# A change to a kernel

A Trainium2 kernel in raw Bass. Each change is traced through the code before it is run; then its result is given, and at the end why.

## The inputs

From the reference program:

~~~python
kernel_name = 'mk_flamingo_gated_d2_seqx_r4_f5c8e8'
~~~

The reference program's inputs, by name, type and shape:

~~~text
x: float32 [4, 512, 256]
ctx_1024: float32 [4, 512, 256]
mask_BxS2_bk1: bool [4, 512]
mask_SxS2_fk1: float32 [512, 512]
g_xattn: float32 [2]
g_ffn: float32 [2]
L0_xattn_relative_bias: float32 [1, 16, 512, 512]
L0_xattn_Wq: float32 [256, 256]
L0_xattn_bq: float32 [256]
L0_xattn_Wk: float32 [256, 256]
L0_xattn_bk: float32 [256]
L0_xattn_Wv: float32 [256, 256]
L0_xattn_bv: float32 [256]
L0_xattn_Wo: float32 [256, 256]
L0_xattn_bo: float32 [256]
L0_ffn_Wp1: float32 [256, 128]
L0_ffn_bp1: float32 [128]
L0_ffn_Wp2: float32 [128, 8]
L0_ffn_bp2: float32 [8]
L0_ffn_W1: float32 [8, 256, 512]
L0_ffn_b1: float32 [8, 512]
L0_ffn_W2: float32 [8, 512, 256]
L0_ffn_b2: float32 [8, 256]
L0_ffn_Wo: float32 [256, 256]
L0_ffn_bo: float32 [256]
L1_xattn_Wq: float32 [256, 256]
L1_xattn_bq: float32 [256]
L1_xattn_Wk: float32 [256, 256]
L1_xattn_bk: float32 [256]
L1_xattn_Wv: float32 [256, 256]
L1_xattn_bv: float32 [256]
L1_xattn_Wo: float32 [256, 256]
L1_xattn_bo: float32 [256]
L1_ffn_gate_w: float32 [8, 256]
L1_ffn_experts_gate_up: float32 [8, 704, 256]
L1_ffn_experts_down: float32 [8, 256, 352]
L1_ffn_shared_gate_w: float32 [704, 256]
L1_ffn_shared_up_w: float32 [704, 256]
L1_ffn_shared_down_w: float32 [256, 704]
L1_ffn_shared_expert_gate_w: float32 [1, 256]
~~~

## The kernel

This version passes the check below. Parts that the changes do not touch are left out, as marked.

~~~python
from contextlib import ExitStack
import concourse.bass as bass
from concourse import mybir
ALU = mybir.AluOpType
ACT = mybir.ActivationFunctionType
F32 = mybir.dt.float32
F32R = mybir.dt.float32r
U32 = mybir.dt.uint32
U8 = mybir.dt.uint8
I32 = mybir.dt.int32
P = 128
HP = P // 2
B, S, D = 4, 512, 256
H, DH = 16, 16
N = B * S
DC = D // P
TT = N // P
# ... lines 18 to 21 left out
HG = 4
# ... lines 23 to 31 left out
PARTS = 8
# ... lines 33 to 48 left out
def load_context(eng, w, a, ld, b):
    eng.dma_start(w.cT[:, :, b * S:(b + 1) * S],
                  a["ctxT"].rearrange("(c p) n -> p c n", p=P)[:, :, b * S:(b + 1) * S]).then_inc(ld.ctx[b], 16)
def load_rest(eng, sb, w, a, ld):
    L = "L0_xattn_"
# ... lines 54 to 65 left out
    eng.dma_start(w.bv[:, :], a[L + "bv"].partition_broadcast(P)).then_inc(ld.v, 16)
# ... lines 67 to 70 left out
def load_bias(eng, at, bias_dram, hg, j):
    slot = (hg * HG + j) % BIAS_SLOTS
    src = bias_dram.rearrange("h (p t) k -> h p t k", p=P)
    eng.dma_start(at.bias[slot], src[hg * HG + j]).then_inc(at.bias_loaded[slot], 16)
def load_operand(eng, at, dram, per_head_bias, which, hg, b, batches=1):
    dst = at.ks if which else at.qs
    parts = dram.qk[which].rearrange("(g j h) d s n -> g h d s j n", j=HG // 2, h=2)
    for row, part, times in RUNS[which]:
        row += 1 if per_head_bias and row == KS else 0
        for half in range(2):
            src = parts[hg, half, :, :, :, b * S:(b + batches) * S]
            if part is None:
# ... lines 83 to 85 left out
            for i in range(times):
                first = half * HP + row + i
                rows = slice(first, first + (2 * DH if part is None else (DH - 1) * times + 1), times)
                eng.dma_start(dst[rows, :, b % 2:b % 2 + batches, :].rearrange("p j b t -> p j (b t)").bitcast(F32),
                              src.bitcast(F32)).then_inc(at.qk_loaded[b % 2], 16)
def load_keymask(eng, at, dram, b, batches=1):
    src = dram.keymask[b:b + batches, :].rearrange("b t -> (b t)").unsqueeze(0).unsqueeze(1)
    for half in range(2):
        eng.dma_start(at.ks[half * HP + KS:half * HP + KS + 1, :, b % 2:b % 2 + batches, :].rearrange(
            "p j b t -> p j (b t)").bitcast(F32), src.to_broadcast([1, HG // 2, batches * S]).bitcast(F32)
                      ).then_inc(at.qk_loaded[b % 2], 16)
def load_qk(eng, at, dram, per_head_bias, hg, b):
    for which in range(2):
        load_operand(eng, at, dram, per_head_bias, which, hg, b)
    if per_head_bias:
        load_keymask(eng, at, dram, b)
def projection_phase(nc, sem, sb, w, at, a, dram, ld, tag):
    mask_kept, mask_stored = sem(tag + "mask_kept"), sem(tag + "mask_stored")
    consts, gates_ready, q_scaled = sem(tag + "consts"), sem(tag + "gates_ready"), sem(tag + "q_scaled")
    stats_done, mv_done, var_ready = sem(tag + "stats_done"), sem(tag + "mv_done"), sem(tag + "var_ready")
# ... lines 106 to 122 stand in the diff
    def part(n, i):
        return sb.parts[:, home[n // 2], i, n % 2, :]
    def store(eng, g, i):
        which, mo, b = place(2 * g)
        rows = dram.qk[which, mo * H // 2:(mo + 1) * H // 2, :, i, b * S:(b + 2) * S].rearrange("h d n -> (h d) n")
        eng.dma_start(rows.bitcast(F32), sb.parts[:, home[g], i, :, :].rearrange("p b t -> p (b t)").bitcast(F32)
                      ).then_inc(stored[g], 16)
# ... lines 130 to 139 stand in the diff
            load_rest(sp, sb, w, a, ld)
            sp.wait_ge(mask_kept, 1)
            sp.dma_start(dram.keymask.bitcast(F32), w.mf[:, :].bitcast(F32)).then_inc(mask_stored, 16)
            store_low(sp, 0)
            store_low(sp, 1)
            load_bias(sp, at, a["bias"], 0, 0)
            sp.wait_ge(mask_stored, 16)
            load_keymask(sp, at, dram, 0, 2)
            sp.wait_ge(stored[0], 32)
            load_operand(sp, at, dram, True, 1, 0, 0, 2)
            for j in range(1, HG - 1):
                load_bias(sp, at, a["bias"], 0, j)
            sp.wait_ge(consts, 3)
            store_low(sp, 4)
            sp.wait_ge(stored[4], 32)
            load_operand(sp, at, dram, True, 0, 0, 0, 2)
            store_low(sp, 5)
            load_bias(sp, at, a["bias"], 0, HG - 1)
            store_low(sp, KEY_LATE[0])
            sp.wait_ge(ld.o, 32)
        @block.gpsimd
        def _(pool):
# ... lines 162 to 173 left out
            nc.gpsimd.memset(at.vq[:, :, :, :, DH:DH + 1], 1.0).then_inc(consts, 1)
# ... lines 175 to 193 stand in the diff
                for c in range(DC):
# ... lines 195 to 201 left out
            def project(n):
                which, mo, b = place(n)
                if which == 0:
                    pe.wait_ge(xT_kept, b + 1)
# ... lines 206 to 209 left out
                src = w.cT if which else sb.xT
# ... lines 211 to 223 left out
            turn(2)
# ... lines 225 to 232 stand in the diff
            act.dma_start(w.bqk[:, 1, :], a["L0_xattn_bk"]).then_inc(ld.bk, 16)
# ... lines 234 to 237 left out
            def head(n):
                which, mo, b = place(n)
                act.wait_ge(proj_done, n + 1)
                if n == 2 * LAST:
# ... lines 242 to 250 stand in the diff
                nc.scalar.activation(sb.std[:, rows], sb.rstd[:, rows], ACT.Sqrt).then_inc(std_ready, 1)
            def keep_x(g):
                act.wait_ge(turned, g + 1)
                nc.scalar.activation(sb.xT[:, :, g * S:(g + 1) * S],
                                     sb.ps[:, 4 + 2 * (g % 2):6 + 2 * (g % 2), :], ACT.Copy).then_inc(xT_kept, 1)
            act.wait_ge(ld.bk, 16)
# ... lines 257 to 263 stand in the diff
            for n in range(5, NK):
                head(n)
            keep_x(0)
# ... lines 267 to 284 stand in the diff
        @block.vector
        def _(dve):
            def cut_parts(n):
                which, mo, b = place(n)
                dve.wait_ge(head_done, n + 1)
                if n == 2 * LAST:
# ... lines 291 to 301 stand in the diff
                    nc.vector.bn_stats(sb.stats[:, t, :], sb.x[:, t, :]).then_inc(stats_done, 1)
            def variance(i):
# ... lines 304 to 308 left out
                nc.vector.tensor_scalar(sb.rstd[:, rows], sb.mv[:, rows, 1], EPS, None, ALU.add).then_inc(var_ready, 1)
# ... lines 310 to 341 left out
            normalise(2)
# ... lines 343 to 355 stand in the diff
    qk_loaded, bias_loaded = at.qk_loaded, at.bias_loaded
# ... lines 357 to 364 left out
    out_kept = sem(tag + "out_kept")
# ... lines 366 to 371 stand in the diff
        for hg in range(GROUPS):
# ... lines 373 to 386 left out
    for n in range(HEADS):
        act_upto[n] = sum(len(act_tiles(i)) for i in range(n + 1))
# ... lines 389 to 402 left out
    for n in range(HEADS):
        ring_tiles(between(n)[0])
        if n % HG == 0 and n >= 2 * HG:
            ring_out()
# ... lines 407 to 412 stand in the diff
        return AHEAD + 4 * n + (2 if n else 0)
    def slot(b, j):
        return j + HG * (b % 2) if j < HG - 1 else j
    with nc.Block() as block:
        @block.sync
        def _(sp):
            def zero_slots(hg):
                sp.wait_ge(at.zeros_ready, 2)
                rows = slice(hg * SLOT_TILES // GROUPS, (hg + 1) * SLOT_TILES // GROUPS)
                dst = dram.xs.rearrange("(r p) d -> p r d", p=P)[:, rows, :]
                sp.dma_start(dst[:, :, 0:D], sb.zeros[:, :].unsqueeze(1).to_broadcast([P, SLOT_TILES // GROUPS, D])
                             ).then_inc(zeroed, 16)
                sp.dma_start(dst[:, :, D:DW], sb.spare[:, rows, :].bitcast(F32)).then_inc(zeroed, 16)
            def next_bias(hg, j):
# ... lines 427 to 429 left out
                load_bias(sp, at, bias_dram, hg + 1, j)
            if at.store_late is not None:
                at.store_late(sp)
            def body(hg, first, last):
                for b in range(at.loaded_ahead if first else 1, B):
                    sp.wait_ge(scores_done, (hg * 4 + b) * 16 + 16)
                    for stored in at.stored_early if first and b == 2 else ():
                        sp.wait_ge(*stored)
                    load_qk(sp, at, dram, per_head_bias, hg, b)
                    if per_head_bias and b == 1 and not (first or last):
                        next_bias(hg, 0)
# ... lines 441 to 446 stand in the diff
                if not last:
                    sp.wait_ge(scores_done, (hg * 4 + 4) * 16 + 16)
                    load_qk(sp, at, dram, per_head_bias, hg + 1, 0)
# ... lines 450 to 453 left out
        def _(pe):
            pe.nop().then_inc(scores_done, 32)
            def scores(u):
                for n, k in order[u:u + 2]:
                    hg, b, j = n // M, n % M // HG, n % HG
                    place = tile_place[at_order[n, k]]
                    loads = hg * 2 + b // 2 + 1 - (b % 2 if at.joint_load else 0)
# ... lines 461 to 464 left out
                    rows = slice(j % 2 * HP, j % 2 * HP + KEPT)
# ... lines 466 to 472 stand in the diff
                    if kt % 2 == 0:
# ... lines 474 to 482 left out
            def values(hg, b, kt):
                if kt == 0:
                    pe.wait_ge(exp_first, hg * B + b + 1)
# ... lines 486 to 491 stand in the diff
                    pair = at.pT[:, slot(b, j), kt // 2 * 2:kt // 2 * 2 + 2, :].rearrange(
# ... lines 493 to 497 left out
            def turn_out(hg, b):
# ... lines 499 to 503 left out
                                               sb.ident[:, :])
# ... lines 505 to 510 stand in the diff
                    u = tiles_issued(hg * M + m)
                    if not (first and b == 0):
                        values(*before(hg, b), j)
                    early, late = between(hg * M + m)
                    for i in range(0, early, 2) if u < len(order) else ():
# ... lines 516 to 524 stand in the diff
                        values(hg, B - 1, kt)
                    turn_out(hg, B - 1)
            groups(pe, body)
        @block.vector
        def _(dve):
            dve.nop().then_inc(biased, 2)
            dve.nop().then_inc(out_done, 1)
            def add_bias(u):
                n, k = order[u]
                hg, b, j = n // M, n % M // HG, n % HG
                bias = hg * HG + j if per_head_bias else 0
                if per_head_bias and b == 0 and k == 0:
                    dve.wait_ge(bias_loaded[bias % BIAS_SLOTS], (bias // BIAS_SLOTS + 1) * 16)
# ... lines 538 to 540 left out
                nc.vector.tensor_tensor_reduce(
                    at.s[n % 4][:, k, :], sb.ps[:, ring_bank(tile_place[u]), :], at.bias[bias % BIAS_SLOTS][:, k, :],
                    -1.0, 3.0e38, ALU.add, ALU.min, at.nmax[:, n % 4, k:k + 1]).then_inc(biased, 1)
# ... lines 544 to 549 left out
            def normalise(hg, b):
                dve.wait_ge(sums_ready, hg * B + b + 1)
                dst = sb.tok[:, b * QT:(b + 1) * QT, 0:D].rearrange("p t (g f) -> p g t f", g=GROUPS)
                nc.vector.tensor_tensor(
# ... lines 554 to 561 stand in the diff
                    u = tiles_issued(hg * M + m)
                    early, late = between(hg * M + m)
                    for i in range(early) if u < len(order) else ():
                        add_bias(u + i)
                    if j == 0 and not (first and b < 2):
                        invert_sums(*before(*before(hg, b)))
# ... lines 568 to 573 stand in the diff
                    invert_sums(hg, B - 1)
                    normalise(hg, B - 1)
            groups(dve, body)
        @block.scalar
        def _(act):
# ... lines 579 to 581 left out
            def subtract_max(n):
                for k in act_tiles(n):
                    act.wait_ge(biased, at_order[n, k] + 1 + 2)
                    s = at.s[n % 4][:, k, :]
                    nc.scalar.activation(s, s, ACT.Identity, bias=at.nmax[:, n % 4, k:k + 1],
# ... lines 587 to 596 left out
                                         sb.ps[:, 2:4, cols], ACT.Exp).then_inc(done, 1)
            def keep_out(hg, b):
# ... lines 599 to 612 stand in the diff
                        subtract_max(1)
                    if j == HG - 1:
# ... lines 615 to 624 left out
        def _(pool):
# ... lines 626 to 628 left out
            def subtract_max(n, k):
                pool.wait_ge(biased, at_order[n, k] + 1 + 2)
                s = at.s[n % 4][:, k, :]
                nc.gpsimd.tensor_scalar(s, s, -1.0, at.nmax[:, n % 4, k:k + 1],
# ... lines 633 to 638 stand in the diff
                    src[:, bass.ds(hg, 1), :, :].rearrange("p g t (j d) -> p (g t) j d", j=HG)).then_inc(v_ready, 1)
            for n, k in pool_tiles(0):
                subtract_max(n, k)
            def body(hg, first, last):
# ... lines 643 to 650 left out
def output_phase(nc, sem, sb, w, tag, args, m):
# ... lines 652 to 655 left out
    norm_done, turned, xT_kept = sem(tag + "norm_done"), sem(tag + "turned"), sem(tag + "xT_kept")
# ... lines 657 to 662 left out
    with nc.Block() as block:
        @block.sync
        def _(sp):
# ... lines 666 to 668 left out
        def _(pe):
# ... lines 670 to 679 left out
            def turn_normed(g):
                pe.wait_ge(norm_done, B * (g + 1))
                if g >= 2:
                    pe.wait_ge(xT_kept, g - 1)
# ... lines 684 to 697 left out
            def gate_logits(g):
                pe.wait_ge(xT_kept, g + 1)
# ... lines 700 to 733 left out
        def _(pool):
            nc.gpsimd.memset(m.gw[:, :, E1 + 1:GW], 0.0).then_inc(gw_padded, 1)
            for g in range(QT):
                xs = tile_of(sb.x, g)
                nc.gpsimd.tensor_tensor(xs, xs, w.bo[:, :].unsqueeze(1).to_broadcast([P, B, D]),
                                        ALU.add).then_inc(bias_added, 1)
        @block.scalar
        def _(act):
# ... lines 742 to 750 left out
            def keep_normed(g):
                act.wait_ge(turned, g + 1)
                nc.scalar.activation(turned_tile_of(g), banks(g), ACT.Copy).then_inc(xT_kept, 1)
# ... lines 754 to 768 left out
        def _(dve):
            def add(g):
                dve.wait_ge(bias_added, g + 1)
                for v in range(2):
                    dve.wait_ge(proj_done, 2 * g + v + 1)
                    xs = tile_of(sb.x, g)[:, 2 * v:2 * v + 2, :]
                    nc.vector.scalar_tensor_tensor(xs, sb.ps[:, 4 + 2 * (g % 2) + v, :].rearrange("p (a d) -> p a d", a=2), w.gate, xs,
                                                   ALU.mult, ALU.add).then_inc(added, 1)
            def statistics(g):
# ... lines 778 to 785 left out
                nc.vector.tensor_scalar(sb.rstd[:, B * g:B * (g + 1)], sb.mv[:, B * g:B * (g + 1), 1], EPS, None,
                                        ALU.add).then_inc(var_ready, 1)
# ... lines 788 to 796 left out
            for g in range(QT):
                add(g)
# ... lines 799 to 802 left out
def middle_phase(nc, sem, sb, w, at, a, dram, f, ld, stored, cleared, tag):
# ... lines 804 to 813 left out
    d_done, down_kept, v_copied = sem(tag + "d_done"), sem(tag + "down_kept"), sem(tag + "v_copied")
    hid_scaled, hid_added, consts = sem(tag + "hid_scaled"), sem(tag + "hid_added"), sem(tag + "consts")
    head_done, low_done = sem(tag + "head_done"), sem(tag + "low_done")
# ... lines 817 to 822 left out
        after = [key[2 * b], key[2 * b + 1]] + (query[b - 1] if b else []) + (query[b] if b == B - 1 else [])
# ... lines 824 to 829 left out
    d_release = [(v_copied, use[1] + 1) if use[0] == "v" else (down_kept, DC * use[1] + use[2] + 1)
# ... lines 831 to 837 left out
    def part_rows(use, part):
        which, b, mo = use
        rows = dram.qk[1 if which == "k" else 0, mo * H // 2:(mo + 1) * H // 2, :, part, b * S:(b + 1) * S]
# ... lines 841 to 844 left out
    with nc.Block() as block:
        @block.sync
        def _(sp):
# ... lines 848 to 852 left out
            L = "L1_xattn_"
            sp.dma_start(w.v[:, :, :], a[L + "Wv"].rearrange("(c p) n -> p c n", p=P)).then_inc(ld.v, 16)
            sp.dma_start(w.bv[:, :], a[L + "bv"].partition_broadcast(P)).then_inc(ld.v, 16)
            for b in range(B):
                sp.dma_start(w.cT[:, :, b * S:(b + 1) * S],
# ... lines 858 to 868 left out
            def store(m):
                sp.wait_ge(low_done, m + 1)
                sp.dma_start(part_rows(cuts[m], 1), sb.parts[:, m % PARTS, 1, :].bitcast(F32)
                             ).then_inc(stored[m % PARTS], 16)
# ... lines 873 to 880 left out
            sp.dma_start(at.bias[0], a["mask"].rearrange("(p t) k -> p t k", p=P)).then_inc(ld.mask, 16)
            load_expert(2)
            for m in range(2):
                store(m)
            load_expert(3)
            for m in range(2, len(cuts)):
                for b in range(2):
                    if m == cuts.index(query[b][0]) + 4:
                        for use in (key[2 * b], query[b][0]):
                            k = cuts.index(use)
                            sp.wait_ge(stored[k % PARTS], 32 * (k // PARTS + 1))
                        load_qk(sp, at, dram, False, 0, b)
                store(m)
            sp.wait_ge(ld.o, 32)
        @block.gpsimd
        def _(pool):
            for b in range(B):
                xs = tiles_of(sb.x, b)
                nc.gpsimd.tensor_tensor(xs, xs, w.bo[:, :].unsqueeze(1).to_broadcast([P, QT, D]),
                                        ALU.add).then_inc(bias_added, 1)
# ... lines 901 to 905 left out
            nc.gpsimd.iota(sb.spare[:, :, :], pattern=[[P, SLOT_TILES], [0, DW - D]], base=2 * N,
                           channel_multiplier=1).then_inc(at.zeros_ready, 1)
            pool.wait_ge(ffn_scaled, 1)
            for v in range(TT // 2):
                pool.wait_ge(norm_done, QT * (v // 2 + 1))
                xs, hs = sb.x[:, 2 * v:2 * v + 2, :], f.gh[:, v % 2, :, :]
                nc.gpsimd.tensor_tensor(xs, xs, f.bo[:, :].unsqueeze(1).to_broadcast([P, 2, D]),
                                        ALU.add).then_inc(hid_added, 1)
# ... lines 914 to 918 left out
                nc.gpsimd.tensor_tensor(xs, xs, hs, ALU.add).then_inc(hid_added, 1)
        @block.tensor
        def _(pe):
# ... lines 922 to 979 left out
            def project(use):
# ... lines 981 to 988 left out
                src = w.cT if which == "k" else sb.xT
# ... lines 990 to 994 left out
            def values(v):
# ... lines 996 to 998 left out
                for i in range(2):
                    t = 2 * v + i
                    for c in range(DC):
                        last = nc.tensor.matmul(sb.ps[:, d_bank(("v", v)), i * D:(i + 1) * D],
                                                w.cT[:, c, t * P:(t + 1) * P], w.v[:, c, :],
# ... lines 1004 to 1065 left out
        def _(act):
# ... lines 1067 to 1074 left out
            def route_gelu(b):
                act.wait_ge(r1_done, b + 1)
                nc.scalar.activation(f.r1[:, b:b + 1], sb.ps[:, 0, 0:1], ACT.Gelu, bias=f.bp1[:, 0:1]).then_inc(r1_kept, 1)
            def gelu(b, mo):
# ... lines 1079 to 1081 left out
                nc.scalar.activation(f.h[:, b % 2, mo, :], sb.ps[:, u_bank(ups[b][mo]), :], ACT.Gelu,
                                     bias=f.b1[:, b % 2, mo:mo + 1]).then_inc(gelu_done, 1)
            def head(use):
                m = cuts.index(use)
                act.wait_ge(u_done, u_order.index(use) + 1)
                if m >= PARTS:
                    act.wait_ge(stored[m % PARTS], 32 * (m // PARTS))
                nc.scalar.activation(sb.parts[:, m % PARTS, 0, :], sb.ps[:, u_bank(use), :], ACT.Identity,
                                     bias=bias_of(use)).then_inc(head_done, 1)
                act.wait_ge(head_done, m + 1)
                act.dma_start(part_rows(use, 0), sb.parts[:, m % PARTS, 0, :].bitcast(F32)).then_inc(stored[m % PARTS], 16)
# ... lines 1093 to 1129 left out
        def _(dve):
            def add_attention(b):
                dve.wait_ge(bias_added, b + 1)
                for v in range(2):
                    dve.wait_ge(o_done, 2 * b + v + 1)
                    xs = sb.x[:, QT * b + 2 * v:QT * b + 2 * v + 2, :].rearrange("p a d -> p (a d)")
                    nc.vector.scalar_tensor_tensor(xs, sb.ps[:, 2 + v, :], w.gate, xs,
                                                   ALU.mult, ALU.add).then_inc(added, 1)
            def add_ffn(b):
                for v in range(2):
# ... lines 1140 to 1142 left out
                    nc.vector.scalar_tensor_tensor(xs, sb.ps[:, 2 + v, :], f.gate03, xs,
                                                   ALU.mult, ALU.add).then_inc(added, 1)
            def statistics(k):
# ... lines 1146 to 1154 left out
                nc.vector.tensor_scalar(sb.rstd[:, QT * b:QT * (b + 1)], sb.mv[:, QT * b:QT * (b + 1), 1], EPS, None,
                                        ALU.add).then_inc(var_ready, 1)
# ... lines 1157 to 1167 left out
            def choose(b):
                dve.wait_ge(r2_done, b + 1)
                nc.vector.tensor_tensor(f.logits[:, b, :], sb.ps[0:1, 1, 0:E0], f.bp2[:, :], ALU.add).then_inc(logits_kept, 1)
# ... lines 1171 to 1174 left out
            def keep_v(v):
                dve.wait_ge(d_done, d_order.index(("v", v)) + 1)
                nc.vector.tensor_tensor(
                    sb.v[:, 2 * v:2 * v + 2, :], sb.ps[:, d_bank(("v", v)), :].rearrange("p (a d) -> p a d", a=2),
                    w.bv[:, :].unsqueeze(1).to_broadcast([P, 2, D]), ALU.add).then_inc(v_copied, 1)
            def keep_down(b):
                for mo in range(DC):
# ... lines 1182 to 1184 left out
                    nc.vector.tensor_scalar(f.rT[:, mo, :], sb.ps[:, d_bank(("down", b, mo)), :],
                                            f.b2[:, b % 2, mo:mo + 1], None, ALU.add).then_inc(down_kept, 1)
            def cut_parts(use):
                m = cuts.index(use)
                dve.wait_ge(head_done, m + 1)
                if m >= PARTS:
                    dve.wait_ge(stored[m % PARTS], 32 * (m // PARTS))
                nc.vector.scalar_tensor_tensor(sb.parts[:, m % PARTS, 1, :], sb.ps[:, u_bank(use), :], bias_of(use),
                                               sb.parts[:, m % PARTS, 0, :], ALU.add, ALU.subtract).then_inc(low_done, 1)
# ... lines 1194 to 1248 left out
def mixture_phase(nc, sem, sb, m, args, scr, zeroed, out):
# ... lines 1250 to 1263 left out
    xT_kept = sem("xT_kept")
# ... lines 1265 to 1295 left out
    with nc.Block() as block:
        @block.sync
        def _(sp):
# ... lines 1299 to 1329 left out
        def _(pool):
# ... lines 1331 to 1351 left out
            pool.wait_ge(zeroed, 16 * 2 * (H // HG))
# ... lines 1353 to 1378 left out
            def body(it, first, last):
                for u in range(step_tiles(last)):
# ... lines 1381 to 1383 left out
                    elif not first:
# ... lines 1385 to 1389 left out
            for b in range(B):
                pool.wait_ge(y_loaded[b], 16 * 2)
                rows = slice(QT * b, QT * (b + 1))
                nc.gpsimd.tensor_tensor(m.yg[1][:, rows, :], m.yg[0][:, rows, 0:D], m.yg[1][:, rows, :],
                                        ALU.add).then_inc(y_summed, 1)
        @block.tensor
        def _(pe):
# ... lines 1397 to 1438 left out
            def turn_x(it, u):
                pe.wait_ge(xg_loaded[u % 4], (it + (u // 4 + 1)) * 16)
                pe.wait_ge(xT_kept, it * 4 + (u + 1))
# ... lines 1442 to 1445 left out
            def up(it, u, e):
                pe.wait_ge(xT_kept, it * 4 + (u + 2))
# ... lines 1448 to 1479 left out
            def body(it, first, last):
                earlier = None if first else expert_of(it - 1, 3)
                for u in range(step_tiles(last)):
                    expert = expert_of(it, u)
                    if not (first and u == 0):
# ... lines 1485 to 1488 left out
                    if not (first and u == 0):
# ... lines 1490 to 1504 left out
        def _(act):
            act.nop().then_inc(xT_kept, 1)
# ... lines 1507 to 1520 left out
            def keep_x(it, u):
                act.wait_ge(x_turned, it * 4 + (u + 1 + 4))
                act.wait_ge(up_done, it * 4 + (u + 1))
                nc.scalar.activation(m.xgT[:, u % 2, :, :].rearrange("p c s -> p (c s)"), sb.ps[:, 4, 0:D],
                                     ACT.Copy).then_inc(xT_kept, 1)
# ... lines 1526 to 1535 left out
            def body(it, first, last):
                for u in range(step_tiles(last)):
                    if not (first and u == 0):
# ... lines 1539 to 1547 left out
        def _(dve):
# ... lines 1549 to 1555 left out
            def by_expert(col):
                return col.to_broadcast([P, TT, E])
            def gating():
# ... lines 1559 to 1569 left out
                link(nc.vector.tensor_reduce(m.sum[:, :], m.e[:, :, :], mybir.AxisListType.X, ALU.add))
                link(nc.vector.reciprocal(m.rsum[:, :], m.sum[:, :]))
                link(nc.vector.tensor_tensor(m.e[:, :, :], m.e[:, :, :], by_expert(m.rsum[:, :].unsqueeze(2)), ALU.mult))
# ... lines 1573 to 1580 left out
                iota = m.count[:, 0:E].unsqueeze(1).to_broadcast([P, TT, E])
# ... lines 1582 to 1584 left out
                nc.vector.tensor_tensor(m.hot[:, 2, :, :], m.hot[:, 0, :, :], m.hot[:, 1, :, :], ALU.add).then_inc(hot_ready, 1)
                shared_product(0, 0, 1)
                for c in range(2):
                    link(nc.vector.tensor_tensor(m.sel[:, :, :], m.hot[:, c, :, :], m.e[:, :, :], ALU.mult))
                    link(nc.vector.tensor_reduce(m.w[:, c, :], m.sel[:, :, :], mybir.AxisListType.X, ALU.add))
                dve.wait_ge(shared_gate, 1)
                link(nc.vector.tensor_scalar(m.sw[:, :], m.sw[:, :], 1.0, 3.0e38, ALU.add, ALU.min))
                link(nc.vector.reciprocal(m.w[:, 2, :], m.sw[:, :]))
                link(nc.vector.tensor_scalar(m.w[:, :, :], m.w[:, :, :], m.gate, None, ALU.mult))
            def slots():
# ... lines 1595 to 1598 left out
                for e in range(E):
                    last = nc.vector.tensor_tensor_scan(m.upto[:, :, e], m.tri[:, 1, 0:TT], m.total[:, :, e], 0.0,
                                                        ALU.mult, ALU.add)
                link(last)
                link(nc.vector.tensor_scalar(m.edge[:, :], m.count[:, 0:TT], float(P), None, ALU.mult))
                link(nc.vector.tensor_tensor(m.above[:, :, :], m.upto[:, TT - 1, :].unsqueeze(2).to_broadcast([P, E, TT]),
                                             m.edge[:, :].unsqueeze(1).to_broadcast([P, E, TT]), ALU.is_gt))
                link(nc.vector.tensor_reduce(m.tiles[:, :], m.above[:, :, :], mybir.AxisListType.X, ALU.add))
                link(nc.vector.tensor_tensor_scan(m.ends[:, :], m.tri[:, 1, 0:E], m.tiles[:, :], 0.0, ALU.mult, ALU.add))
# ... lines 1608 to 1610 left out
                link(nc.vector.tensor_tensor(m.upto[:, :, :], m.upto[:, :, :], before, ALU.add))
                link(nc.vector.tensor_tensor(m.upto[:, :, :], m.upto[:, :, :],
                                             m.starts[:, :].unsqueeze(1).to_broadcast(tile), ALU.add))
                shared_product(0, 0, 2)
                for c in range(2):
                    link(nc.vector.tensor_tensor(m.sel[:, :, :], m.hot[:, c, :, :], m.upto[:, :, :], ALU.mult))
                    link(nc.vector.tensor_reduce(m.slotf[:, c, :], m.sel[:, :, :], mybir.AxisListType.X, ALU.add))
                link(nc.vector.tensor_copy(m.slot[:, :, :], m.slotf[:, :, :]))
                link(nc.vector.tensor_tensor(m.past[:, :, :], m.count[:, :].unsqueeze(2).to_broadcast([P, ST, E]),
                                             m.ends[:, :].unsqueeze(1).to_broadcast([P, ST, E]), ALU.is_ge))
                link(nc.vector.tensor_reduce(m.tile_f[:, :], m.past[:, :, :], mybir.AxisListType.X, ALU.add))
# ... lines 1622 to 1636 left out
            def shared_add(half, b):
                for q in range(QT):
                    t = b * QT + q
                    dve.wait_ge(s_down, half * TT + t + 1)
                    nc.vector.scalar_tensor_tensor(sb.x[:, t, :], sb.ps[:, down_bank(half, b, q), 0:D], m.w[:, 2, t:t + 1],
                                                   sb.x[:, t, :], ALU.mult, ALU.add).then_inc(x_added, 1)
            def expert_add(b):
# ... lines 1644 to 1646 left out
                nc.vector.tensor_tensor(sb.x[:, rows, :], sb.x[:, rows, :], m.yg[1][:, rows, :],
                                        ALU.add).then_inc(y_added, 1)
# ... lines 1649 to 1666 left out
            def body(it, first, last):
                for u in range(step_tiles(last)):
# ... lines 1669 to 1671 left out
                    elif not first:
# ... lines 1673 to 1688 left out
def build(nc, a, out):
    ctx = ExitStack()
    with ctx:
        names = [0]
        layer_sems, used = [ctx.enter_context(ExitStack())], []
        def sem(name):
            used.append(layer_sems[0].enter_context(nc.semaphore(name)))
            return used[-1]
        def buffers(stack):
            def made(name, shape, dt):
                names[0] += 1
                return stack.enter_context(nc.sbuf_tensor(f"{name}_{names[0]}", shape, dt))
            return made
        def dram(name, shape, dt):
            return nc.dram_tensor(name, shape, dt, kind="Internal").ap()
        sb, buf = Names(), buffers(ctx)
        sb.x = buf("x", [P, TT, D], F32)
        sb.tok = buf("tok", [P, TT, DW], F32)
        sb.xT = buf("xT", [P, DC, N], F32)
        sb.ident = buf("ident", [P, P], F32)
        sb.stats = buf("stats", [P, TT, 6], F32)
        sb.mv = buf("mv", [P, TT, 2], F32)
        sb.std = buf("std", [P, TT], F32)
        sb.rstd = buf("rstd", [P, TT], F32)
        sb.gates = buf("gates", [P, 4], F32)
        sb.rawg = buf("rawg", [P, 4], F32)
        sb.gate03 = buf("gate03", [P, 1], F32)
        sb.warm = buf("warm", [P, 2], F32)
        sb.zeros = buf("zeros", [P, D], F32)
        sb.spare = buf("spare", [P, SLOT_TILES, DW - D], I32)
        sb.ps = ctx.enter_context(nc.psum_tensor("ps", [P, 8, 512], F32))
        aw = Names()
        aw.o = buf("o", [P, DC, D], F32)
        aw.bo = buf("bo", [P, D], F32)
        scratch = Names()
        scratch.keymask = dram("keymask_scratch", [B, S], F32R)
        scratch.xs = dram("slots_in", [SLOT_TILES * P, DW], F32)
        scratch.ys = dram("slots_out", [2 * N + SLOT_TILES * P, D], F32)
        scratch.qk = [dram(f"qk_scratch{i}", [2, H, DH, 2, N], F32R) for i in range(2)]
        def input_loads(layer):
            ld, made = Names(), lambda name: ctx.enter_context(nc.semaphore(f"L{layer}_{name}_loaded"))
            ld.k, ld.bk, ld.v, ld.q, ld.o, ld.mask, ld.gates = [made(s) for s in ("k", "bk", "v", "q", "o", "mask", "gates")]
            ld.x, ld.ctx = [made(f"x{b}") for b in range(B)], [made(f"ctx{b}") for b in range(B)]
            return ld
        def attention_buffers(layer, at, made):
            sb.v = made("v", [P, TT, D], F32)
            bias = made("bias", [P, HG if layer == 0 else 1, QT, S], F32)
            at.bias = [bias[:, i, :, :] for i in range(HG if layer == 0 else 1)]
            at.qs = made("qs", [P, HG // 2, 2, S], F32R)
            at.ks = made("ks", [P, HG // 2, 2, S], F32R)
# ... lines 1739 to 1754 stand in the diff
        ld = input_loads(0)
        for layer in range(2):
            if layer == 0:
                at.qk_loaded = [sem(f"qk_loaded{i}") for i in range(2)]
            at.bias_loaded = [sem(f"bias_loaded{j}") for j in range(BIAS_SLOTS if layer == 0 else 0)]
            dr = Names()
            dr.qk, dr.keymask, dr.xs = scratch.qk[layer], scratch.keymask, scratch.xs
            if layer == 0:
                projection_phase(nc, sem, sb, aw, at, a, dr, ld, "p0_")
            pm.close()
            with ExitStack() as am:
# ... lines 1766 to 1772 left out
                at.oT = buf("oT", [P, S], F32)
# ... lines 1774 to 1780 stand in the diff
                attention_buffers(1, at, buffers(mem))
                projection_buffers(1, buffers(pm))
                ld = input_loads(1)
            aw.gate = sb.gates[:, layer:layer + 1]
            with ExitStack() as fm:
                if layer == 0:
# ... lines 1787 to 1807 left out
                    stored = [ctx.enter_context(nc.semaphore(f"L1_stored{i}")) for i in range(PARTS)]
# ... lines 1809 to 1811 left out
                    layer_sems[0] = ctx.enter_context(ExitStack())
# ... lines 1813 to 1819 stand in the diff
                    m.gw = buf("gw", [P, DC, GW], F32)
# ... lines 1821 to 1824 left out
                    m.sum = buf("sum", [P, TT], F32)
# ... lines 1826 to 1865 left out
                    output_phase(nc, sem, sb, aw, "o1_", a, m)
                    mixture_phase(nc, sem, sb, m, a, scratch, zeroed, out)
def load_gate(sp, m, a, router_loaded):
    sp.dma_start(m.gw[:, :, 0:E1 + 1], a["gate_w"].rearrange("(c p) e -> p c e", p=P)).then_inc(router_loaded, 16)
    for half in range(2):
# ... lines 1871 to 1877 left out
    for chunk, row, h, src, n in SHARED_ROWS[half]:
        sp.dma_start(m.sdn[row:row + n, half, chunk, :], a["down"][E1 + h, src:src + n, :]
                     ).then_inc(m.half_loaded[half], 16)
def kernel(**inputs):
# ... lines 1882 to 1891 left out
    laid = {
        "x": i["x"],
        "ctxT": i["ctx_1024"].reshape(N, D).T,
        "keymask": i["mask_BxS2_bk1"].view(_np.uint32),
        "mask": i["mask_SxS2_fk1"],
        "bias": i["L0_xattn_relative_bias"][0],
# ... lines 1898 to 1922 left out
~~~

## The check

Each version is built for the chip and then run in the instruction-level simulator with its race detector on. The run must end, and the outputs must be finite and agree with the reference within bounds. A version can fail by a data race, a semaphore race, a deadlock, NaN or inf, wrong values, a read of memory that it has not written, or a refusal by the build. The simulator fills memory that was never written with NaN and refuses most reads of bytes that still belong to an earlier tile.

## Change 1, to the kernel above

~~~diff
--- before.py
+++ after.py
@@ -106,17 +106,16 @@
     std_ready, rstd_ready = sem(tag + "std_ready"), sem(tag + "rstd_ready")
     norm_done, turned, xT_kept = sem(tag + "norm_done"), sem(tag + "turned"), sem(tag + "xT_kept")
     proj_done, head_done, low_done = sem(tag + "proj_done"), sem(tag + "head_done"), sem(tag + "low_done")
-    v_done, v_copied = sem(tag + "v_done"), sem(tag + "v_copied")
     NK = DC * B
     NT = 2 * NK
-    NV = TT // 2
     KEY_EARLY, KEY_LATE, QUERY_EARLY, QUERY_LATE = (0, 1), (2, 3), (4, 5), (6, 7)
     FIRST, LAST = KEY_EARLY[0], QUERY_LATE[-1]
     home = {g: i for i, g in enumerate(KEY_EARLY[1:] + QUERY_EARLY + KEY_LATE + QUERY_LATE)}
     home[FIRST] = home[LAST]
     stored = [sem(tag + f"stored{g}") for g in range(NT // 2)]
-    at.loaded_ahead, at.joint_load = 2, True
-    at.stored_early = [(stored[g], 32) for g in KEY_EARLY + QUERY_EARLY]
+    at.loaded_ahead, at.joint_load, at.first_late_v = 2, True, 0
+    at.stored_first = [(stored[g], 32) for g in (KEY_EARLY[1], QUERY_EARLY[0])]
+    at.stored_early = [(stored[g], 32) for g in KEY_EARLY + QUERY_EARLY + KEY_LATE[:1]]
     at.stored_late = [(stored[g], 32) for g in KEY_LATE + QUERY_LATE]
     def place(n):
         return 1 if n < NK else 0, n % NK // B, n % B
@@ -130,10 +129,16 @@
     def store_low(sp, g):
         sp.wait_ge(low_done, 2 * g + 2)
         store(sp, g, 1)
+    def store_head(act, g):
+        act.wait_ge(head_done, 2 * g + 2)
+        store(act, g, 0)
     def store_late(sp):
         for g in KEY_LATE[1:] + QUERY_LATE:
             store_low(sp, g)
-    at.store_late = store_late
+    def store_late_heads(act):
+        for g in KEY_LATE:
+            store_head(act, g)
+    at.store_late, at.store_late_heads = store_late, store_late_heads
     with nc.Block() as block:
         @block.sync
         def _(sp):
@@ -175,19 +180,6 @@
             pool.wait_ge(consts, 5)
         @block.tensor
         def _(pe):
-            def project_v(v):
-                if v == 0:
-                    pe.wait_ge(ld.v, 32)
-                    pe.wait_ge(xT_kept, B)
-                if v >= 4:
-                    pe.wait_ge(v_copied, v - 3)
-                for i in range(2):
-                    t = 2 * v + i
-                    for c in range(DC):
-                        last = nc.tensor.matmul(sb.ps[:, 4 + v % 4, i * D:(i + 1) * D],
-                                                w.cT[:, c, t * P:(t + 1) * P], w.v[:, c, :],
-                                                start=(c == 0), stop=(c == DC - 1))
-                last.then_inc(v_done, 1)
             def turn(g):
                 if g >= 2:
                     pe.wait_ge(xT_kept, g - 1)
@@ -225,8 +217,6 @@
             turn(3)
             for n in range(NK + 2, NT):
                 project(n)
-            for v in range(NV):
-                project_v(v)
         @block.scalar
         def _(act):
             load_context(act, w, a, ld, 0)
@@ -242,9 +232,6 @@
                     act.wait_ge(stored[FIRST], 32)
                 nc.scalar.activation(part(n, 0), sb.ps[:, n % 4, :], ACT.Identity,
                                      bias=w.bqk[:, which, mo:mo + 1]).then_inc(head_done, 1)
-            def store_head(g):
-                act.wait_ge(head_done, 2 * g + 2)
-                store(act, g, 0)
             def root(i):
                 rows = slice(i * TT // 2, (i + 1) * TT // 2)
                 act.wait_ge(var_ready, i + 1)
@@ -257,7 +244,7 @@
             for n in range(4):
                 head(n)
                 if n % 2:
-                    store_head(n // 2)
+                    store_head(act, n // 2)
             root(0)
             head(4)
             root(1)
@@ -267,18 +254,16 @@
             keep_x(1)
             head(NK)
             head(NK + 1)
-            store_head(4)
+            store_head(act, 4)
             keep_x(2)
             keep_x(3)
             head(NK + 2)
             head(NK + 3)
-            store_head(5)
-            for g in KEY_LATE:
-                store_head(g)
+            store_head(act, 5)
             for g in QUERY_LATE:
                 head(2 * g)
                 head(2 * g + 1)
-                store_head(g)
+                store_head(act, g)
             act.wait_ge(ld.gates, 32)
             nc.scalar.activation(sb.gates[:, :], sb.rawg[:, :], ACT.Tanh).then_inc(gates_ready, 1)
             nc.scalar.activation(sb.warm[:, 1:2], sb.ident[:, 0:1], ACT.Exp)
@@ -291,11 +276,6 @@
                     dve.wait_ge(stored[FIRST], 32)
                 nc.vector.scalar_tensor_tensor(part(n, 1), sb.ps[:, n % 4, :], w.bqk[:, which, mo:mo + 1],
                                                part(n, 0), ALU.add, ALU.subtract).then_inc(low_done, 1)
-            def keep_v(v):
-                dve.wait_ge(v_done, v + 1)
-                nc.vector.tensor_tensor(
-                    sb.v[:, 2 * v:2 * v + 2, :], sb.ps[:, 4 + v % 4, :].rearrange("p (a d) -> p a d", a=2),
-                    w.bv[:, :].unsqueeze(1).to_broadcast([P, 2, D]), ALU.add).then_inc(v_copied, 1)
             def statistics(b):
                 dve.wait_ge(ld.x[b], 16)
                 for t in range(QT * b, QT * b + QT):
@@ -343,13 +323,11 @@
             normalise(3)
             for n in range(NK, NT):
                 cut_parts(n)
-            for v in range(NV):
-                keep_v(v)
             dve.wait_ge(gates_ready, 1)
             nc.vector.tensor_scalar(sb.gate03[:, :], sb.gates[:, 2:3], 0.3, None, ALU.mult)
             dve.wait_ge(ld.o, 32)
             nc.vector.tensor_scalar(w.bo[:, :], w.bo[:, :], sb.gates[:, 0:1], None, ALU.mult)
-def attention_phase(nc, sem, sb, at, dram, bias_dram, zeroed, tag):
+def attention_phase(nc, sem, sb, w, at, dram, ld, bias_dram, zeroed, tag):
     per_head_bias = bias_dram is not None
     KEPT = 3 * DH + 1 if per_head_bias else 3 * DH
     LOADS = 2 * sum(times for which in range(2) for _, _, times in RUNS[which]) + (2 if per_head_bias else 0)
@@ -366,6 +344,7 @@
     out_turned = sem(tag + "out_turned")
     sums_ready = sem(tag + "sums_ready")
     out_done = sem(tag + "out_done")
+    v_done, v_copied = sem(tag + "v_done"), sem(tag + "v_copied")
     GROUPS = H // HG
     M = HG * B
     def groups(eng, body):
@@ -407,6 +386,11 @@
         ring_tiles(between(n)[1])
     ring_out()
     ring_out()
+    late_v = range(at.first_late_v, TT // 2)
+    NV = len(late_v)
+    among_scores = max(NV - HG, 0)
+    def v_bank(i):
+        return 6 - i if i < among_scores else 6
     def ring_bank(place):
         return (0, 1, 7)[place % 3]
     def tiles_issued(n):
@@ -441,6 +425,7 @@
                     for stored in at.stored_late if first and b == 2 else ():
                         sp.wait_ge(*stored)
                     if per_head_bias and first and b == 2:
+                        sp.wait_ge(v_copied, NV)
                         next_bias(hg, 0)
                     if zeroed is not None and b == 2:
                         zero_slots(hg)
@@ -466,7 +451,22 @@
                     nc.tensor.matmul(sb.ps[:, ring_bank(place), :],
                                      at.qs[rows, j // 2, b % 2, k * P:(k + 1) * P],
                                      at.ks[rows, j // 2, b % 2, :], start=True, stop=True).then_inc(scores_done, 1)
+            def project_v(i, halves):
+                if i == 0 and 0 in halves:
+                    pe.wait_ge(ld.v, 32)
+                if i > among_scores and 0 in halves:
+                    pe.wait_ge(v_copied, i)
+                for half in halves:
+                    t = 2 * late_v[i] + half
+                    for c in range(DC):
+                        last = nc.tensor.matmul(sb.ps[:, v_bank(i), half * D:(half + 1) * D],
+                                                w.cT[:, c, t * P:(t + 1) * P], w.v[:, c, :],
+                                                start=(c == 0), stop=(c == DC - 1))
+                if 1 in halves:
+                    last.then_inc(v_done, 1)
             def turn(hg, m):
+                if hg == 0 and m == 0 and among_scores:
+                    pe.wait_ge(v_copied, among_scores)
                 pe.wait_ge(less_max, act_upto[hg * M + m])
                 pe.wait_ge(pool_less_max, pool_upto[hg * M + m])
                 for kt in range(QT):
@@ -486,6 +486,8 @@
                 else:
                     pe.wait_ge(exp1 if kt >= 2 else exp0, hg * M + HG * b + HG + 1)
                 if kt == 0:
+                    if NV and hg == 0 and b == 0:
+                        pe.wait_ge(v_copied, NV)
                     pe.wait_ge(v_ready, hg * B + b + 1)
                     pe.wait_ge(out_kept, hg * B + b + 1)
                 for j in range(HG):
@@ -505,6 +507,8 @@
                 last.then_inc(out_turned, 1)
             for u in range(0, AHEAD, 2):
                 scores(u)
+                if u // 2 < among_scores:
+                    project_v(u // 2, (0, 1))
             def body(hg, first, last):
                 for m in range(M):
                     b, j = m // HG, m % HG
@@ -516,9 +520,13 @@
                         scores(u + i)
                     if j == 0 and not (first and b < 2):
                         turn_out(*before(*before(hg, b)))
+                    if NV and first and b == 0:
+                        project_v(among_scores + j, (0,))
                     turn(hg, m)
                     for i in range(early, early + late, 2) if u + early < len(order) else ():
                         scores(u + i)
+                    if NV and first and b == 0:
+                        project_v(among_scores + j, (1,))
                 if last:
                     turn_out(hg, B - 2)
                     for kt in range(QT):
@@ -554,8 +562,18 @@
                     dst[:, bass.ds(hg, 1), :, :].rearrange("p g t (j d) -> p (g t) j d", j=HG),
                     turned_out(hg, b)[:, :, :, 0:DH], at.rsum[:, :, :].unsqueeze(3).to_broadcast([P, QT, HG, DH]),
                     ALU.mult).then_inc(out_done, 1)
+            def keep_v(i):
+                v = late_v[i]
+                dve.wait_ge(v_done, i + 1)
+                nc.vector.tensor_tensor(
+                    sb.v[:, 2 * v:2 * v + 2, :], sb.ps[:, v_bank(i), :].rearrange("p (a d) -> p a d", a=2),
+                    w.bv[:, :].unsqueeze(1).to_broadcast([P, 2, D]), ALU.add).then_inc(v_copied, 1)
+            for stored in at.stored_first:
+                dve.wait_ge(*stored)
             for u in range(AHEAD):
                 add_bias(u)
+                if u % 2 and u // 2 < among_scores:
+                    keep_v(u // 2)
             def body(hg, first, last):
                 for m in range(M):
                     b, j = m // HG, m % HG
@@ -568,6 +586,8 @@
                         normalise(*before(*before(hg, b)))
                     for i in range(early, early + late) if u + early < len(order) else ():
                         add_bias(u + i)
+                    if NV and first and b == 0:
+                        keep_v(among_scores + j)
                 if last:
                     invert_sums(hg, B - 2)
                     normalise(hg, B - 2)
@@ -599,14 +619,18 @@
                 act.wait_ge(av_done, hg * B + b + 1 + 2)
                 act.wait_ge(out_turned, hg * B + b + 1)
                 nc.scalar.activation(at.oT[:, :], sb.ps[:, 6, :], ACT.Copy).then_inc(out_kept, 1)
+            if at.store_late_heads is not None:
+                at.store_late_heads(act)
             subtract_max(0)
             for stored in at.stored_early:
                 act.wait_ge(*stored)
             def body(hg, first, last):
                 for m in range(M):
                     b, j = m // HG, m % HG
-                    for stored in at.stored_late if first and m == HG else ():
+                    for stored in at.stored_late if first and m == 2 else ():
                         act.wait_ge(*stored)
+                    if NV and first and m == HG:
+                        act.wait_ge(v_copied, NV)
                     if j == 3 and not (first and b == 0):
                         keep_out(*before(hg, b))
                     if first and m == 0:
@@ -633,6 +657,9 @@
                                         ALU.mult, ALU.add).then_inc(pool_less_max, 1)
             def keep_values(hg, b):
                 pool.wait_ge(av_done, hg * B + b + 1)
+                made = sum(v < 2 * b + 2 for v in late_v)
+                if hg == 0 and made:
+                    pool.wait_ge(v_copied, made)
                 src = sb.v[:, b * QT:(b + 1) * QT, :].rearrange("p t (g f) -> p g t f", g=GROUPS)
                 nc.gpsimd.tensor_copy(
                     at.vq[:, b % 2, :, :, 0:DH],
@@ -1739,16 +1766,16 @@
             at.vq = made("vq", [P, 2, QT, HG, VW], F32)
         def projection_buffers(layer, made):
             aw.qk = made("qk", [P, 2, DC, D], F32)
-            aw.v = made("v", [P, DC, D], F32)
             aw.bqk = made("bqk", [P, 2, DC], F32)
-            aw.bv = made("bv", [P, D], F32)
-            aw.cT = made("cT", [P, DC, N], F32)
             if layer == 0:
                 aw.m8 = made("m8", [B, S // 4], U32)
                 aw.mf = made("mf", [B, S], F32R)
                 sb.parts = made("parts", [P, DC * B - 1, 2, 2, S], F32R)
             else:
                 sb.parts = made("parts", [P, PARTS, 2, S], F32R)
+            aw.v = made("v", [P, DC, D], F32)
+            aw.bv = made("bv", [P, D], F32)
+            aw.cT = made("cT", [P, DC, N], F32)
         mem, pm, at = ExitStack(), ExitStack(), Names()
         attention_buffers(0, at, buffers(mem))
         projection_buffers(0, buffers(pm))
@@ -1774,7 +1801,7 @@
                 if layer == 0:
                     at.bias.append(buf("bias_more", [P, QT, S], F32)[:, :, :])
                 zeroed = sem("zeroed") if layer == 1 else None
-                attention_phase(nc, sem, sb, at, dr, a["bias"] if layer == 0 else None, zeroed, f"a{layer}_")
+                attention_phase(nc, sem, sb, aw, at, dr, ld, a["bias"] if layer == 0 else None, zeroed, f"a{layer}_")
             mem.close()
             if layer == 0:
                 mem, pm = ExitStack(), ExitStack()
@@ -1813,7 +1840,7 @@
                     middle_phase(nc, sem, sb, aw, at, a, next_dr, f, ld, stored, cleared, "m_")
                     first_layer.close()
                     at.stored_early, at.stored_late = [(done, STORED) for done in stored], []
-                    at.store_late = None
+                    at.store_late, at.store_late_heads, at.stored_first, at.first_late_v = None, None, [], TT // 2
                     at.loaded_ahead, at.joint_load = 2, False
                 else:
                     m, buf = Names(), buffers(fm)
~~~

### Trace

1. Hunks in order.
- Projection head: drops `v_done, v_copied, NV`; adds `at.first_late_v = 0` and `at.stored_first` for groups 1 and 4; group 2 joins `stored_early`.
- `store_head` takes the engine. `store_late_heads` moves the head stores of groups 2 and 3 into attention.
- PE, ACT and DVE of the projection lose `project_v`, the KEY_LATE stores and `keep_v`.
- Attention gets `w, ld`, new `v_done, v_copied`, `v_bank` (banks 6, 5, 4, 3, then 6), `project_v` and `keep_v`.
- New waits: SP before `next_bias`, PE before `turn` and `values`, DVE on `stored_first`, ACT at m == 2 and m == HG, Pool in `keep_values`.
- `projection_buffers`: `v, bv, cT` move behind `parts`, for both layers.
- Layer 1 gets `stored_first = []`, `store_late_heads = None`, `first_late_v = TT // 2`.

2. Counts. Layer 0: `late_v` = 0..7, NV = 8, `among_scores` = 4. PE projects i = 0..3 after `scores(0,2,4,6)`, in banks 6, 5, 4, 3. The bodies m = 0..3 project i = 4..7 in bank 6. Layer 1: `range(8, 8)` is empty, so NV = 0 and no projection runs.

3. Bank 6 reuse. Could i = 4 overwrite i = 0 before DVE reads it? `if i > among_scores` skips i = 4, and half 0 comes before `turn`. The ring has three banks (0, 1, 7), and DVE's queue is strict FIFO: bias 0, bias 1, `keep_v(0)`, bias 2, and so on. PE's waits inside `scores` are left out, but reuse of a ring bank by tiles 6 and 7 needs the bias of tiles 3 and 4, which come after `keep_v(0)`. For i = 5, `pe.wait_ge(v_copied, 5)` holds. Closed as far as printed.

4. Other banks. `turn` first waits for `v_copied` 4, which frees banks 3 to 5. `values` at b = 0 waits for 8, which frees bank 6. Half 1 starts with `start=True` in the same bank as half 0. The Trainium skill (PSUM page) says that such a start clears bits and not data. Half 0 is already complete and nothing accumulates onto it later, so its numbers stay.

5. Cycles. DVE in body 0 does its biases, then `keep_v(4)` waits for `v_done` 5. PE gives that after `turn(0,0)` and its late scores, which need the subtractions of head 0, whose biases DVE has already issued. Body 3 gives `v_done` 8 and then `v_copied` 8. ACT waits for 8 at m = 4, PE in `values` at m = 4, SP only after issuing `load_qk` of batch 2. Pool waits for 2, 4, 6, 8 for b = 0..3. No cycle is visible.

6. Stores in layer 0. `stored[2]` needs its head store from ACT. `store_late_heads(act)` stands before the `stored_early` wait, and SP stored the low part in the projection. Group 3's low part goes out in `at.store_late(sp)`, ahead of SP's body. ACT's wait at m == 2 can be met.

7. Layer 0 addresses, from the start of `pm`, in bytes, unpadded: `qk` 0–4096, `bqk` to 4112, `m8` to 4624, `mf` to 6672, `parts` 6672–64016 in homes of 8192, `v` to 66064, `bv` to 67088, `cT` to 83472. After `pm.close()` the attention stack lies there; its list is partly left out. The waits indicate the layout: `stored_first` names groups 1 and 4, homes 0 and 1 (6672–23056), and makes DVE wait before writing `at.s`. So part of `at.s` lies low in this region. Seven `pT` slots of 8192 would follow; slots 0 and 1 fit the early waits, slots 2 and 3 the wait at m == 2, slots 5 and 6 over `v` and `cT` the wait at m == HG. `oT` is first written after that, and `bias_more` after SP's wait for NV. Layer 0 is consistent.

8. Reads of `cT`, `v`, `bv` after `pm.close()`: the bytes were loaded under those names. PE waits for `ld.v` 32, and the context was already consumed by the key projections. By step 7 no new writer reaches them before `v_copied` 8.

9. Layer 1 under the same move. Old order: `qk` 4096, `v` 2048, `bqk` 16, `bv` 1024, `cT` 16384, so `parts` stood, unpadded, at 23568–56336. New order, unpadded: `parts` starts after `qk` and `bqk`, at 4112, and ends at 36880, in slots of 4096: slot 0 4112–8208, slot 1 8208–12304, slot 2 12304–16400. Does `at.s` now lie over them? The attention stack starts again where `pm` started, and by step 7 `at.s` occupies low addresses there. Two 8192-byte score buffers would cover 0–16384, that is slots 0 to 2. Before the change they lay over `qk`, `v` and `cT`, which were idle.

10. Who orders the layer 1 stores before the DVE writes? Stores use slot `m % PARTS`, twice per slot. The first use is waited for by the second (`stored[...] , 32 * (m // PARTS)`). For the second use, SP in the middle phase waits only for `key[2 * b]` and `query[b][0]` of b = 0, 1, and finally `ld.o`. With `after` as printed, the cuts are 2, 4, 4 and 6 long: query[1][0] is m = 8 (slot 0), so m = 9 and m = 10 in slots 1 and 2 get no printed wait. The whole set is waited for as `at.stored_early` with count `STORED`, by ACT before its exponentials and by SP at b == 2.

11. DVE in attention of layer 1: `for stored in at.stored_first` is an empty loop. `add_bias(0)` onwards writes `at.s[n % 4]` after scores of batch 0, which need only `qk_loaded[0]`, whose load SP issues at m = 8. That chain contains no completion of stores 9 and 10. Could queue order help? The DMA page says that two DMAs on one queue are not ordered and that only the completion semaphore orders them; the head stores also go out on ACT. ACT's later wait does not hold back DVE's first tiles. The store reads of `parts` and the DVE writes are unordered.

12. What weakens this: the allocation lines of `at.s` are left out, and middle-phase lines of ACT could contain another wait. Yet ACT's attention waits exist exactly because these stores are outstanding there, and layer 0 received the corresponding DVE wait for the same overlap.

13. Forecast: layer 0 looks sound. The first fault expected is in layer 1, where DVE writes score buffers over `parts` slots whose store DMAs nothing has awaited. That is a data race on SBUF, and it does not depend on values.

Verdict before the run: it fails with a data race (chance of passing: 35 in 100).

### Result

The version failed with a data race.

~~~text
RaceCondition: Single-core race (core 0)
WRITE(s_66) without proper synchronization with prior op READ(parts_43) that updates L1_stored1 to 48, but this WRITE only waited on L1_stored1 >= 32. The prior op is SDMA packets on HWDGE queue of Activation (qActDynamicHW) engines 0,1,2,3,4,5,6,7,8,9,10,11,12,13,14,15 (#21 on engine 0).
Prior Instruction I-6458 : ACT DMACopy wait:S[m_head_done]>=10 out=[dt.float32@qk_scratch1_set+524800:[[4096, 128], [1, 512]]] in=[dt.float32@parts_43_set+1024:[[8192, 128], [1, 512]]] queue=qActDynamicHW mode=Copy oob_is_err=True cce_op=AluOpType.bypass single_packet=False ant_dge_precooked=True  update:S[L1_stored1]+=16
Current Instruction I-10342 : DVE TENSOR_TENSOR_REDUCE_ADD_MIN wait:S[a1_scores_done]>=36 out=[dt.float32@s_66_set+1536:[[4096, 128], [1, 512]], dt.float32@nmax_64_set+3:[[16, 128], [1, 1]]] in=[dt.float32@ps_set:[[4096, 128], [1, 512]], dt.float32@bias_37_set+1536:[[2048, 128], [1, 512]], 300000000000000000000000000000000000000, -1] isa_opcode=174 verify=True op_name=TENSOR_TENSOR_REDUCE_ADD_MIN rd1_en=True subdim=0 shape=CustomDveShape.TTSS imm2=0.0 row=1 perf_max=0 stateful=False 
~~~

## Trying a fix

Steps 9 to 11 found this: `m_head_done` 10 is cut 9's head store from `parts` slot 1, raising `L1_stored1` to 48; DVE's write to `s_66` follows only 32. Layer 1 needs `parts` above `v`, `bv`, `cT` again; this spares the early biases a wait.

~~~diff
--- before.py
+++ after.py
@@ -1772,9 +1772,9 @@
                 aw.mf = made("mf", [B, S], F32R)
                 sb.parts = made("parts", [P, DC * B - 1, 2, 2, S], F32R)
-            else:
-                sb.parts = made("parts", [P, PARTS, 2, S], F32R)
             aw.v = made("v", [P, DC, D], F32)
             aw.bv = made("bv", [P, D], F32)
             aw.cT = made("cT", [P, DC, N], F32)
+            if layer == 1:
+                sb.parts = made("parts", [P, PARTS, 2, S], F32R)
         mem, pm, at = ExitStack(), ExitStack(), Names()
         attention_buffers(0, at, buffers(mem))
~~~

Layer 1's `parts` returns to bytes 23568 to 56336, unpadded, where the passing kernel had it with the same waits and an empty `stored_first`. Only `bqk` and `v` swap places below it, both idle during attention. The space total is unchanged, and layer 0 keeps its new layout and late value projection. The remaining risk is a second fault hidden behind this one. Chance of passing: 88 in 100.

The patched version passed the check.

The run confirms that the race is gone and that layer 0's new order passes (no chip run). With the new order kept for layer 0, the patch cures the overlap by placement, with no added wait, and gives up only layer 1's share of the move. "Layer 1 needs `parts` above `v`, `bv`, `cT` again" is too strong: a full-count DVE wait could also order the accesses. That way was not run. The passing kernel also had no `stored_first` list at all; what matches is that DVE has no such wait in layer 1. The allocation of `at.s` is left out, but by the bounds below `s_66` ends under byte 20496, below `parts` at 23568, unpadded.

## Why change 1 failed

The rule is on the Trainium skill's DMA page: only the full completion increment shows that a DMA's data has moved. A wait satisfied by an earlier use of the same slot does not cover the later one.

Before the change, placement protected these lines: `qk`, `v`, `bqk`, `bv` and `cT` filled the low bytes, so DVE's first scores did not reach `parts` and needed no wait for its stores. On a chip DVE could overwrite bytes still being stored, so harm is possible (not run).

The trace in hindsight. Steps 9 to 11 decided it: the layer 1 addresses, the second use of slot 1 with no wait, and the empty `stored_first` loop.

One number is wrong. Step 9: "Two 8192-byte score buffers would cover 0–16384". With base 0 the reported write, k = 3 of head 0, would end at 8192, below slot 1 at 8208, unpadded. The reported overlap needs, unpadded, a base above 16 and below 4112. The size, 16384, is right. With a base above 16 the buffers end above 16400, so they also reach slot 3, and "slots 0 to 2" is one slot short.

The result settles step 12's doubt: `s_66` does meet `parts`, and no left-out ACT line ordered them. That `at.s` lies low was inferred from `stored_first` in step 7. The eight early tiles (step 2), ring reuse (step 3), the `pT` placement (step 7) and the exact `qk_loaded` wait (step 11) also rested on left-out lines. The trace named no second fault, and the patched version showed none in the check.

To carry over. When an allocation order shared by two layers is changed for one of them, recompute the byte ranges in both, and check that each compute writer over the reused bytes is ordered after the completion of every DMA that still reads them, for example by a wait for its full count, its own or another engine's.
